# A change to a kernel

A Trainium2 kernel in Tile for eight cores. Each change is traced through the code before it is run; then its result is given, and at the end why.

## The reference

~~~python
import numpy as np
import jax
import jax.numpy as jnp
def _softmax(x, axis=-1):
    return jax.nn.softmax(x, axis=axis)
def _gelu(x):
    return jax.nn.gelu(x, approximate=True)
def _silu(x):
    return jax.nn.silu(x)
def _sigmoid(x):
    return jax.nn.sigmoid(x)
def _layernorm(x, axis=-1, eps=1e-05):
    m = jnp.mean(x, axis=axis, keepdims=True)
    v = jnp.var(x, axis=axis, keepdims=True)
    return (x - m) / jnp.sqrt(v + eps)
def _scatter_add(tgt, idx, src, axis=0):
    return tgt.at[idx].add(src)
def _segment_sum(src, seg, n):
    return jax.ops.segment_sum(src, seg, n)
kernel_name = 'mk_prb_d1_jaxref_r4_b132f3'
def setup_float32(seed: int=0):
    np.random.seed(seed)
    _w = jnp.asarray
    def _L0_attn_setup():
        import jax, jax.numpy as jnp
        import numpy as np
        B, S, HID = (4, 1024, 256)
        H, D = (16, 64)
        EPS = 1e-06
        def _phi(x):
            return jax.nn.elu(x) + 1.0
        key = jax.random.key(0)
        ks = jax.random.split(key, 9)
        sc = 1.0 / np.sqrt(HID)
        return {'x': jax.random.normal(ks[0], (B, S, HID), jnp.float32), 'Wq': jax.random.normal(ks[1], (HID, H * D), jnp.float32) * sc, 'bq': jnp.zeros((H * D,), jnp.float32), 'Wk': jax.random.normal(ks[2], (HID, H * D), jnp.float32) * sc, 'bk': jnp.zeros((H * D,), jnp.float32), 'Wv': jax.random.normal(ks[3], (HID, H * D), jnp.float32) * sc, 'bv': jnp.zeros((H * D,), jnp.float32), 'Wo': jax.random.normal(ks[4], (H * D, HID), jnp.float32) * sc, 'bo': jnp.zeros((HID,), jnp.float32)}
    _L0_attn_in = _L0_attn_setup()
    def _L0_ffn_setup():
        import jax, jax.numpy as jnp
        import numpy as np
        D_MODEL = 256
        DEPTH = 8
        M = 2 ** DEPTH
        N_INTERNAL = M - 1
        B, T = (8, 1024)
        def _leaf_probs(gate):
            BT = gate.shape[0]
            lp = jnp.ones((BT, M), dtype=gate.dtype)
            for level in range(DEPTH):
                n = 2 ** level
                half = M // (2 * n)
                g = gate[:, n - 1:2 * n - 1]
                f = jnp.stack([1.0 - g, g], axis=-1)
                f = jnp.broadcast_to(f[..., None], (BT, n, 2, half))
                lp = lp * f.reshape(BT, M)
            return lp
        key = jax.random.key(0)
        ks = jax.random.split(key, 7)
        x = jax.random.normal(ks[0], (B, T, D_MODEL), dtype=jnp.float32)
        Wq = jax.random.normal(ks[1], (D_MODEL, D_MODEL), dtype=jnp.float32) * 0.02
        routers = jax.random.normal(ks[2], (N_INTERNAL, D_MODEL), dtype=jnp.float32) * 0.02
        leaf_keys = jax.random.normal(ks[3], (M, D_MODEL), dtype=jnp.float32) * 0.02
        leaf_values = jax.random.normal(ks[4], (M, D_MODEL), dtype=jnp.float32) * 0.02
        Wout_w = jax.random.normal(ks[5], (D_MODEL, D_MODEL), dtype=jnp.float32) * 0.02
        Wout_b = jax.random.normal(ks[6], (D_MODEL,), dtype=jnp.float32) * 0.02
        return {'x': x, 'Wq': Wq, 'routers': routers, 'leaf_keys': leaf_keys, 'leaf_values': leaf_values, 'Wout_w': Wout_w, 'Wout_b': Wout_b}
    _L0_ffn_in = _L0_ffn_setup()
    _d = {'L0_attn_x': _L0_attn_in['x'], 'L0_attn_Wq': _L0_attn_in['Wq'], 'L0_attn_bq': _L0_attn_in['bq'], 'L0_attn_Wk': _L0_attn_in['Wk'], 'L0_attn_bk': _L0_attn_in['bk'], 'L0_attn_Wv': _L0_attn_in['Wv'], 'L0_attn_bv': _L0_attn_in['bv'], 'L0_attn_Wo': _L0_attn_in['Wo'], 'L0_attn_bo': _L0_attn_in['bo'], 'L0_ffn_Wq': _L0_ffn_in['Wq'], 'L0_ffn_routers': _L0_ffn_in['routers'], 'L0_ffn_leaf_keys': _L0_ffn_in['leaf_keys'], 'L0_ffn_leaf_values': _L0_ffn_in['leaf_values'], 'L0_ffn_Wout_w': _L0_ffn_in['Wout_w'], 'L0_ffn_Wout_b': _L0_ffn_in['Wout_b']}
    _x0 = _d['L0_attn_x']
    _d['L0_attn_x'] = jax.random.normal(jax.random.fold_in(jax.random.key(0), 1), (4, 2048, 256), dtype=_x0.dtype)
    del _x0
    return _d
def reference_float32(L0_attn_x, L0_attn_Wq, L0_attn_bq, L0_attn_Wk, L0_attn_bk, L0_attn_Wv, L0_attn_bv, L0_attn_Wo, L0_attn_bo, L0_ffn_Wq, L0_ffn_routers, L0_ffn_leaf_keys, L0_ffn_leaf_values, L0_ffn_Wout_w, L0_ffn_Wout_b):
    def _L0_attn_ref(x, Wq, bq, Wk, bk, Wv, bv, Wo, bo):
        import jax, jax.numpy as jnp
        import numpy as np
        B, S, HID = (4, 1024, 256)
        H, D = (16, 64)
        EPS = 1e-06
        def _phi(x):
            return jax.nn.elu(x) + 1.0
        bs, n, _ = x.shape
        Q = _phi((x @ Wq + bq).reshape(bs, n, H, D)).transpose(1, 0, 2, 3)
        K = _phi((x @ Wk + bk).reshape(bs, n, H, D)).transpose(1, 0, 2, 3)
        V = (x @ Wv + bv).reshape(bs, n, H, D).transpose(1, 0, 2, 3)
        KV0 = jnp.zeros((bs, H, D, D), x.dtype)
        Ks0 = jnp.zeros((bs, H, D), x.dtype)
        def step(carry, qkv):
            KV, Ks = carry
            qi, ki, vi = qkv
            KV = KV + jnp.einsum('bhd,bhe->bhde', ki, vi)
            Ks = Ks + ki
            num = jnp.einsum('bhd,bhde->bhe', qi, KV)
            den = jnp.einsum('bhd,bhd->bh', qi, Ks)
            return ((KV, Ks), num / (den[..., None] + EPS))
        _, out = jax.lax.scan(step, (KV0, Ks0), (Q, K, V))
        out = out.transpose(1, 0, 2, 3).reshape(bs, n, H * D)
        return out @ Wo + bo
    def _L0_ffn_ref(x, Wq, routers, leaf_keys, leaf_values, Wout_w, Wout_b):
        import jax, jax.numpy as jnp
        import numpy as np
        D_MODEL = 256
        DEPTH = 8
        M = 2 ** DEPTH
        N_INTERNAL = M - 1
        B, T = (8, 1024)
        def _leaf_probs(gate):
            BT = gate.shape[0]
            lp = jnp.ones((BT, M), dtype=gate.dtype)
            for level in range(DEPTH):
                n = 2 ** level
                half = M // (2 * n)
                g = gate[:, n - 1:2 * n - 1]
                f = jnp.stack([1.0 - g, g], axis=-1)
                f = jnp.broadcast_to(f[..., None], (BT, n, 2, half))
                lp = lp * f.reshape(BT, M)
            return lp
        Bv, Tv, d = x.shape
        q = jnp.einsum('btd,ed->bte', x, Wq)
        q_flat = q.reshape(Bv * Tv, d)
        gate = jax.nn.sigmoid(q_flat @ routers.T)
        leaf_prob = _leaf_probs(gate)
        ret = (leaf_prob @ leaf_values).reshape(Bv, Tv, d)
        return jnp.einsum('btd,ed->bte', ret, Wout_w) + Wout_b
    x = L0_attn_x
    xn = _layernorm(x, axis=-1)
    x = x + _L0_attn_ref(xn, L0_attn_Wq, L0_attn_bq, L0_attn_Wk, L0_attn_bk, L0_attn_Wv, L0_attn_bv, L0_attn_Wo, L0_attn_bo) + _L0_ffn_ref(xn, L0_ffn_Wq, L0_ffn_routers, L0_ffn_leaf_keys, L0_ffn_leaf_values, L0_ffn_Wout_w, L0_ffn_Wout_b)
    return x
_drawn_inputs = setup_float32
def setup_float32(seed=0):
    import zlib
    import numpy as np
    out = dict(_drawn_inputs(seed))
    spreads = {'L0_attn_bq': (0.0, 0.8),
     'L0_attn_bk': (0.0, 0.8),
     'L0_attn_bv': (0.0, 0.1),
     'L0_attn_bo': (0.0, 0.1)}
    factors = {'L0_attn_Wq': 6.16,
     'L0_attn_Wk': 3.405,
     'L0_ffn_Wq': 8.0,
     'L0_ffn_routers': 8.0,
     'L0_ffn_leaf_values': 8.0,
     'L0_ffn_Wout_w': 8.0,
     'L0_ffn_Wout_b': 2.793}
    for name, (base, spread) in spreads.items():
        noise = np.random.default_rng([zlib.crc32(name.encode()), seed]).standard_normal(out[name].shape)
        drawn = base * np.exp(spread * noise) if base else spread * noise
        out[name] = jnp.asarray(drawn.astype(out[name].dtype))
    for name, factor in factors.items():
        out[name] = (out[name] * factor).astype(out[name].dtype)
    return out
def setup_inputs():
    return {k: jnp.asarray(v).astype(jnp.bfloat16) for k, v in setup_float32(0).items()}
def reference(**inputs):
    out = reference_float32(**{k: v.astype(jnp.float32) for k, v in inputs.items()})
    return jax.tree.map(lambda v: v.astype(jnp.bfloat16), out)
~~~

## The kernel

This version passes the check below. Lines that stand in the diff are not repeated here, as marked.

~~~python
# ... lines 1 to 4 stand in the diff
from concourse.libnrt import get_dma_mask_from_physical, logical_to_physical_core_id
BF = mybir.dt.bfloat16
F32 = mybir.dt.float32
ACTF = mybir.ActivationFunctionType
ALU = mybir.AluOpType
EPS_LN = 1e-5
# ... lines 11 to 16 stand in the diff
    base = arm.logical - arm.logical % 8
    phys = logical_to_physical_core_id(base + rank, arm.node_id_4)
    return phys % 8, arm.pa.rid, get_dma_mask_from_physical(int(arm) % 128, phys)
def kernel(tc, ins, outs):
    nc = tc.nc
# ... lines 22 to 129 stand in the diff
                psf = ps[:].rearrange("p a b -> p (a b)")
# ... lines 131 to 146 stand in the diff
                ptk = pt.tile([128, 8, 128], BF, name="ptk", tag="pt")
                for t in range(8):
# ... lines 149 to 169 stand in the diff
                    pid, rid, m = _peer(arm, r + 1)
                    cc.remote_dma(Rst[:], Sb[:, NCH - 1, :, :], remote_sem=cc.sems[0], pid=pid,
                                  routing_id=rid, dma_engine_mask=m)
                else:
# ... lines 174 to 315 stand in the diff
~~~

## The check

Each version is built for the chip and then run in the instruction-level simulator with its race detector on. The run must end, and the outputs must be finite and agree with the reference within bounds. A version can fail by a data race, a semaphore race, a deadlock, NaN or inf, wrong values, a read of memory that it has not written, or a refusal by the build. The simulator fills memory that was never written with NaN and refuses most reads of bytes that still belong to an earlier tile. Tile gives a tile its slot at its first write; tiles of one tag take their slots in the order in which the code first writes them, while other ready work may be reordered; a deadlock over slots is found when the kernel is built.

## Change 1, to the kernel above

~~~diff
--- before.py
+++ after.py
@@ -1,4 +1,3 @@
-import numpy as np
 import concourse.bass as bass
 import concourse.tile as tile
 from concourse import mybir
@@ -11,6 +10,7 @@
 EPS_DEN = 1e-6
 NCH = 8
 NARM = 128
+GROUPS = [(0, 2), (2, 4), (4, 6), (6, 7), (7, 8)]
 def input_shard_spec():
     return {"L0_attn_x": (("core_a", "core_b"), "hbm", None)}
 def _peer(arm, rank):
@@ -22,108 +22,115 @@
     x = ins["L0_attn_x"]
     out = outs[0]
     outv = out.rearrange("b (h c p) f -> (b h) p c f", h=2, c=NCH, p=128)
-    ident_np = np.eye(128, dtype=np.float32)
-    mask_np = np.triu(np.ones((128, 128), np.float32))
-    ident_d = nc.inline_tensor(ident_np, name="ident_f32")
-    mask_d = nc.inline_tensor(mask_np, name="mask_f32")
+    row = lambda b: b.rearrange("(o n) -> o n", o=1)
     with (
         tc.sbuf_pool(name="sb", bufs=1) as sb,
-        tc.sbuf_pool(name="wk", bufs=2) as wk,
-        tc.psum_pool(name="pmm", bufs=2) as pmm,
-        tc.psum_pool(name="pnum", bufs=1) as pnum,
+        tc.sbuf_pool(name="wk", bufs=3) as wk,
+        tc.psum_pool(name="pbig", bufs=3) as pbig,
         tc.psum_pool(name="pt", bufs=2) as pt,
     ):
         X = sb.tile([128, NCH, 256], BF, name="X")
         xv = x.rearrange("b (c p) f -> p (b c) f", p=128)
-        ident = sb.tile([128, 128], BF, name="ident")
-        mask = sb.tile([128, 8, 128], BF, name="mask")
-        Wk = sb.tile([128, 2, 1024], BF, name="Wk")
-        Wv = sb.tile([128, 2, 1024], BF, name="Wv")
-        Wq = sb.tile([128, 2, 1024], BF, name="Wq")
+        W = {n: sb.tile([128, 2, 1024], BF, name="W" + n) for n in "kvq"}
+        R = {n: sb.tile([128, 1024], BF, name="R" + n) for n in "kvq"}
         Wo = sb.tile([128, 8, 256], BF, name="Wo")
-        rk = sb.tile([128, 1024], BF, name="rk")
-        rv = sb.tile([128, 1024], BF, name="rv")
-        rq = sb.tile([128, 1024], BF, name="rq")
         FWq = sb.tile([128, 2, 256], BF, name="FWq")
         RT_n = sb.tile([128, 2, 256], BF, name="RT_n")
         LV = sb.tile([128, 2, 256], BF, name="LV")
         WO2 = sb.tile([128, 2, 256], BF, name="WO2")
         b1 = sb.tile([128, 256], BF, name="b1")
         b2 = sb.tile([128, 256], BF, name="b2")
-        wkd = ins["L0_attn_Wk"]
-        wvd = ins["L0_attn_Wv"]
-        wqd = ins["L0_attn_Wq"]
+        ident = sb.tile([128, 128], BF, name="ident")
+        mask = sb.tile([128, 2, 4, 128], BF, name="mask")
+        neg1 = sb.tile([128, 1], F32, name="neg1")
+        epsln = sb.tile([128, 1], F32, name="epsln")
+        junk = sb.tile([128, 1], F32, name="junk")
+        Rst = sb.tile([128, 8, 65], BF, name="Rst")
+        XN = sb.tile([128, NCH, 256], BF, name="XN")
+        Vx = sb.tile([128, NCH, 16, 65], BF, name="Vx")
+        nc.sync.dma_start(out=X[:, 0:2, :], in_=xv[:, 0:2, :])
+        nc.scalar.dma_start(out=X[:, 2:4, :], in_=xv[:, 2:4, :])
+        nc.sync.dma_start(out=X[:, 4:6, :], in_=xv[:, 4:6, :])
+        nc.scalar.dma_start(out=X[:, 6:8, :], in_=xv[:, 6:8, :])
+        nc.vector.memset(neg1[:], -1.0)
+        nc.vector.memset(epsln[:], EPS_LN)
+        nc.vector.memset(XN[:, :, 0:1], 1.0)
+        nc.vector.memset(RT_n[:, 1, :], 0.0)
+        nc.vector.memset(R["k"][0:1, :], -1.0)
+        nc.scalar.activation(out=junk[:], in_=epsln[:], func=ACTF.Sqrt, bias=epsln[:])
+        nc.gpsimd.memset(ident[:], 1.0)
+        nc.gpsimd.affine_select(out=ident[:], in_=ident[:], pattern=[[1, 128]], compare_op=ALU.is_equal,
+                                fill=0.0, base=0, channel_multiplier=-1)
+        def load_w(n, eng):
+            w, b = ins["L0_attn_W" + n], ins["L0_attn_b" + n]
+            eng.dma_start(out=W[n][1:128, 0, :], in_=w[1:128, :])
+            eng.dma_start(out=W[n][:, 1, :], in_=w[128:256, :])
+            eng.dma_start(out=W[n][0:1, 0, :], in_=row(b))
+            eng.dma_start(out=R[n][1:128, :], in_=w[0:1, :].to_broadcast([127, 1024]))
         kv = lambda w: w.rearrange("(k p) n -> p k n", p=128)
-        nc.gpsimd.dma_start(out=ident[:], in_=ident_d[:, :])
-        for q in range(4):
-            nc.sync.dma_start(out=X[:, 2 * q:2 * q + 2, :], in_=xv[:, 2 * q:2 * q + 2, :])
-        nc.scalar.dma_start(out=Wk[:], in_=kv(wkd))
-        nc.scalar.dma_start(out=rk[:], in_=wkd[255:256, :].to_broadcast([128, 1024]))
-        nc.scalar.dma_start(out=Wv[:], in_=kv(wvd))
-        nc.scalar.dma_start(out=rv[:], in_=wvd[255:256, :].to_broadcast([128, 1024]))
-        nc.sync.dma_start(out=FWq[:], in_=kv(ins["L0_ffn_Wq"]))
+        load_w("k", nc.sync)
+        nc.gpsimd.dma_start(out=FWq[:], in_=kv(ins["L0_ffn_Wq"]))
         rt = ins["L0_ffn_routers"]
-        nc.vector.memset(RT_n[:, 1, :], 0.0)
-        nc.sync.dma_start(out=RT_n[:, 0, :], in_=rt[0:128, :])
-        nc.sync.dma_start(out=RT_n[0:127, 1, :], in_=rt[128:255, :])
+        nc.gpsimd.dma_start(out=RT_n[:, 0, :], in_=rt[0:128, :])
+        nc.gpsimd.dma_start(out=RT_n[0:127, 1, :], in_=rt[128:255, :])
+        nc.gpsimd.memset(R["v"][0:1, :], 0.0)
+        nc.gpsimd.memset(R["q"][0:1, :], -1.0)
+        load_w("v", nc.sync)
         nc.sync.dma_start(out=LV[:], in_=kv(ins["L0_ffn_leaf_values"]))
         nc.sync.dma_start(out=WO2[:], in_=kv(ins["L0_ffn_Wout_w"]))
-        row = lambda b: b.rearrange("(o n) -> o n", o=1)
         nc.sync.dma_start(out=b1[:], in_=row(ins["L0_attn_bo"]).to_broadcast([128, 256]))
         nc.sync.dma_start(out=b2[:], in_=row(ins["L0_ffn_Wout_b"]).to_broadcast([128, 256]))
-        nc.sync.dma_start(out=Wq[:], in_=kv(wqd))
-        nc.sync.dma_start(out=rq[:], in_=wqd[255:256, :].to_broadcast([128, 1024]))
+        load_w("q", nc.sync)
         nc.sync.dma_start(out=Wo[:], in_=ins["L0_attn_Wo"].rearrange("(t p) n -> p t n", p=128))
-        mask1 = sb.tile([128, 128], BF, name="mask1")
-        nc.gpsimd.dma_start(out=mask1[:], in_=mask_d[:, :])
-        neg1 = sb.tile([128, 1], F32, name="neg1")
-        nc.vector.memset(neg1[:], -1.0)
-        epsln = sb.tile([128, 1], F32, name="epsln")
-        nc.vector.memset(epsln[:], EPS_LN)
-        Rst = sb.tile([128, 8, 65], BF, name="Rst")
         nc.gpsimd.memset(Rst[:], 0.0)
-        land = [sb.tile([128, 8, 2, 256], BF, name=f"land{g}") for g in range(4)]
+        nc.gpsimd.memset(Vx[:, :, :, 64:65], 1.0)
+        nc.gpsimd.memset(mask[:], 1.0)
+        nc.gpsimd.affine_select(out=mask[:], in_=mask[:], pattern=[[0, 2], [0, 4], [1, 128]], compare_op=ALU.is_ge,
+                                fill=0.0, base=0, channel_multiplier=-1)
+        land = [sb.tile([128, 8, b - a, 256], BF, name=f"land{g}") for g, (a, b) in enumerate(GROUPS)]
         with tc.collective(replica_groups=[list(range(8))],
-                           shared_outs=[Rst[:]] + [l[:] for l in land], sems=5) as cc:
-            XN = sb.tile([128, NCH, 256], BF, name="XN")
+                           shared_outs=[Rst[:]] + [l[:] for l in land], sems=1 + len(GROUPS)) as cc:
             xnT = sb.tile([128, 2, 1024], BF, name="xnT")
-            nc.vector.memset(XN[:, :, 255:256], 1.0)
-            st = sb.tile([128, NCH, 6], F32, name="st")
+            st6 = sb.tile([128, NCH, 6], F32, name="st6")
             mv = sb.tile([128, NCH, 2], F32, name="mv")
             rs = sb.tile([128, NCH], F32, name="rs")
-            for q in range(4):
+            def ln_a(q):
                 for c in (2 * q, 2 * q + 1):
-                    nc.vector.bn_stats(out=st[:, c, :], in_=X[:, c, :])
-                    nc.vector.bn_aggr(out=mv[:, c, :], in_=st[:, c, :])
-                nc.scalar.activation(out=rs[:, 2 * q:2 * q + 2], in_=mv[:, 2 * q:2 * q + 2, 1], func=ACTF.Sqrt, bias=epsln[:])
+                    nc.vector.bn_stats(out=st6[:, c, :], in_=X[:, c, :])
+                    nc.vector.bn_aggr(out=mv[:, c, :], in_=st6[:, c, :])
+                nc.scalar.activation(out=rs[:, 2 * q:2 * q + 2], in_=mv[:, 2 * q:2 * q + 2, 1], func=ACTF.Sqrt,
+                                     bias=epsln[:])
+            def ln_b(q):
                 nc.vector.reciprocal(rs[:, 2 * q:2 * q + 2], rs[:, 2 * q:2 * q + 2])
-                for c in (2 * q, 2 * q + 1):
-                    nc.vector.tensor_scalar(out=XN[:, c, 0:255], in0=X[:, c, 0:255],
-                                            scalar1=mv[:, c, 0:1], scalar2=rs[:, c:c + 1],
-                                            op0=ALU.subtract, op1=ALU.mult)
+                for c, eng in ((2 * q, nc.vector), (2 * q + 1, nc.vector)):
+                    eng.tensor_scalar(out=XN[:, c, 1:256], in0=X[:, c, 1:256],
+                                      scalar1=mv[:, c, 0:1], scalar2=rs[:, c:c + 1],
+                                      op0=ALU.subtract, op1=ALU.mult)
                 ptx = pt.tile([128, 2, 2, 128], BF, name="ptx", tag="pt")
                 for k in range(2):
                     for ci in range(2):
                         nc.tensor.transpose(ptx[:, k, ci, :], XN[:, 2 * q + ci, k * 128:(k + 1) * 128], ident[:])
                 nc.scalar.copy(xnT[:, :, q * 256:(q + 1) * 256], ptx[:].rearrange("p k c t -> p k (c t)"))
-            def prep_w(W, r, bias_ap, name, plus1):
-                nc.vector.tensor_tensor(out=W[:], in0=W[:], in1=r[:].unsqueeze(1).to_broadcast([128, 2, 1024]), op=ALU.subtract)
-                brow = sb.tile([1, 1024], BF, name="brow" + name)
-                nc.gpsimd.dma_start(out=brow[:], in_=row(bias_ap))
-                if plus1:
-                    nc.vector.tensor_scalar_add(brow[:], brow[:], 1.0)
-                nc.gpsimd.dma_start(out=W[127:128, 1, :], in_=brow[:])
-            prep_w(Wk, rk, ins["L0_attn_bk"], "k", True)
-            prep_w(Wv, rv, ins["L0_attn_bv"], "v", False)
-            Vx = sb.tile([128, NCH, 16, 65], BF, name="Vx")
-            nc.gpsimd.memset(Vx[:, :, :, 64:65], 1.0)
+            ln_a(0)
+            ln_a(1)
+            ln_b(0)
+            ln_a(2)
+            ln_b(1)
+            ln_a(3)
+            nc.scalar.activation(out=junk[:], in_=neg1[:], func=ACTF.Exp, bias=neg1[:])
+            ln_b(2)
+            ln_b(3)
+            def prep_w(n):
+                nc.vector.tensor_tensor(out=W[n][:], in0=W[n][:],
+                                        in1=R[n][:].unsqueeze(1).to_broadcast([128, 2, 1024]), op=ALU.subtract)
+            prep_w("k")
             KT = sb.tile([128, 8, 1024], BF, name="KT")
             QT = sb.tile([128, 8, 1024], BF, name="QT")
-            def proj(W, dst, t):
-                ps = pmm.tile([128, 2, 512], F32, name="psj", tag="pmm")
+            def proj(w, dst, t):
+                ps = pbig.tile([128, 2, 512], F32, name="psj", tag="big")
                 for half in range(2):
                     for k in range(2):
-                        nc.tensor.matmul(ps[:, half, :], lhsT=W[:, k, t * 128:(t + 1) * 128],
+                        nc.tensor.matmul(ps[:, half, :], lhsT=w[:, k, t * 128:(t + 1) * 128],
                                          rhs=xnT[:, k, half * 512:(half + 1) * 512],
                                          start=(k == 0), stop=(k == 1))
                 e = wk.tile([128, 1024], BF, name="e")
@@ -131,16 +138,83 @@
                 nc.scalar.activation(out=e[:], in_=psf, func=ACTF.Exp, bias=neg1[:])
                 nc.vector.scalar_tensor_tensor(out=dst[:, t, :], in0=e[:], scalar=1.0, in1=psf,
                                                op0=ALU.min, op1=ALU.max)
+            fq = sb.tile([128, 2, 256], BF, name="fq")
+            f0 = sb.tile([128, 2], F32, name="f0")
+            def transpose_w(src, name):
+                p = pt.tile([128, 2, 2, 128], BF, name="pw", tag="pt")
+                for k in range(2):
+                    for m in range(2):
+                        nc.tensor.transpose(p[:, k, m, :], src[:, m, k * 128:(k + 1) * 128], ident[:])
+                d = sb.tile([128, 2, 256], BF, name=name)
+                nc.vector.tensor_copy(d[:], p[:].rearrange("p k m n -> p k (m n)"))
+                return d
+            G = sb.tile([128, 2, 256], BF, name="G")
+            P = sb.tile([128, 2, 256], BF, name="P")
+            bs = sb.tile([128, 256], F32, name="bs")
+            ff = {}
+            def ffn_g1():
+                nc.vector.tensor_copy(f0[:], FWq[:, :, 0])
+                for k in range(2):
+                    nc.vector.tensor_scalar(out=fq[:, k, :], in0=FWq[:, k, :], scalar1=f0[:, k:k + 1], scalar2=None,
+                                            op0=ALU.subtract)
+                ff["rtT"] = transpose_w(RT_n, "rtT")
+            def ffn_g2():
+                pg = pt.tile([128, 2, 256], F32, name="pg", tag="pt")
+                for cb in range(2):
+                    for k in range(2):
+                        nc.tensor.matmul(pg[:, cb, :], lhsT=fq[:, k, cb * 128:(cb + 1) * 128], rhs=ff["rtT"][:, k, :],
+                                         start=(k == 0), stop=(k == 1))
+                nc.vector.tensor_copy(G[:], pg[:])
+            def ffn_p1():
+                ff["lvT"] = transpose_w(LV, "lvT")
+                ff["woT"] = transpose_w(WO2, "woT")
+            def ffn_p2():
+                nc.vector.tensor_tensor(out=bs[:], in0=b1[:], in1=b2[:], op=ALU.add)
+                nc.vector.tensor_scalar_mul(bs[:], bs[:], 1.0 / 256)
+                pp = pt.tile([128, 2, 256], F32, name="pp", tag="pt")
+                for mb in range(2):
+                    for k in range(2):
+                        nc.tensor.matmul(pp[:, mb, :], lhsT=ff["lvT"][:, k, mb * 128:(mb + 1) * 128],
+                                         rhs=ff["woT"][:, k, :], start=(k == 0), stop=(k == 1))
+                nc.vector.scalar_tensor_tensor(out=P[:], in0=pp[:], scalar=1.0 / 256,
+                                               in1=bs[:].unsqueeze(1).to_broadcast([128, 2, 256]),
+                                               op0=ALU.mult, op1=ALU.add)
+            T = sb.tile([128, NCH, 256], F32, name="T")
+            def gates(cp):
+                pz = pt.tile([128, 2, 256], F32, name="pz", tag="pt")
+                for ci in range(2):
+                    c = 2 * cp + ci
+                    for k in range(2):
+                        nc.tensor.matmul(pz[:, ci, :], lhsT=xnT[:, k, c * 128:(c + 1) * 128], rhs=G[:, k, :],
+                                         start=(k == 0), stop=(k == 1))
+                nc.scalar.activation(out=T[:, 2 * cp:2 * cp + 2, :], in_=pz[:], func=ACTF.Tanh, scale=0.5)
+            lp = [sb.tile([128, NCH, 1 << l], BF, name=f"lp{l}") for l in range(9)]
+            nc.gpsimd.memset(lp[0][:], 1.0)
+            def tree(l):
+                n = 1 << l
+                nv = lp[l + 1][:].rearrange("p c (n two) -> p c n two", two=2)
+                nc.vector.scalar_tensor_tensor(out=nv[:, :, :, 1], in0=T[:, :, n - 1:2 * n - 1], scalar=1.0,
+                                               in1=lp[l][:], op0=ALU.add, op1=ALU.mult)
+                nc.vector.scalar_tensor_tensor(out=nv[:, :, :, 0], in0=lp[l][:], scalar=2.0,
+                                               in1=nv[:, :, :, 1], op0=ALU.mult, op1=ALU.subtract)
+            lpT = sb.tile([128, 2, 1024], BF, name="lpT")
+            def lptr(cp):
+                pl = pt.tile([128, 2, 2, 128], BF, name="pl", tag="pt")
+                for k in range(2):
+                    for ci in range(2):
+                        nc.tensor.transpose(pl[:, k, ci, :], lp[8][:, 2 * cp + ci, k * 128:(k + 1) * 128], ident[:])
+                nc.vector.tensor_copy(lpT[:, :, cp * 256:(cp + 1) * 256], pl[:].rearrange("p k c t -> p k (c t)"))
             for t in range(8):
-                proj(Wk, KT, t)
-            for c in range(NCH):
-                ps = pmm.tile([128, 2, 512], F32, name="psv", tag="pmm")
-                for half in range(2):
-                    for k in range(2):
-                        nc.tensor.matmul(ps[:, half, :], lhsT=xnT[:, k, c * 128:(c + 1) * 128],
-                                         rhs=Wv[:, k, half * 512:(half + 1) * 512],
-                                         start=(k == 0), stop=(k == 1))
-                nc.scalar.copy(Vx[:, c, :, 0:64], ps[:].rearrange("p a (h e) -> p (a h) e", e=64))
+                proj(W["k"], KT, t)
+                if t == 1:
+                    prep_w("v")
+                    ffn_g1()
+                if t == 3:
+                    ffn_g2()
+                if t == 5:
+                    ffn_p1()
+                if t == 7:
+                    ffn_p2()
             Sb = sb.tile([128, NCH, 8, 65], BF, name="Sb")
             Sf = [sb.tile([128, 8, 65], F32, name=f"Sf{i}") for i in range(2)]
             for c in range(NCH):
@@ -149,21 +223,34 @@
                     nc.tensor.transpose(ptk[:, t, :], KT[:, t, c * 128:(c + 1) * 128], ident[:])
                 kt = wk.tile([128, 8, 128], BF, name="kt")
                 nc.vector.tensor_copy(kt[:], ptk[:])
-                pst = pnum.tile([128, 2, 512], F32, name="pst", tag="pnum")
-                psv = pst[:, :, 0:260].rearrange("p a (b e) -> p a b e", e=65)
+                ps = pbig.tile([128, 2, 512], F32, name="psv", tag="big")
+                for half in range(2):
+                    for k in range(2):
+                        nc.tensor.matmul(ps[:, half, :], lhsT=xnT[:, k, c * 128:(c + 1) * 128],
+                                         rhs=W["v"][:, k, half * 512:(half + 1) * 512],
+                                         start=(k == 0), stop=(k == 1))
+                nc.scalar.copy(Vx[:, c, :, 0:64], ps[:].rearrange("p a (h e) -> p (a h) e", e=64))
+                if c < 4:
+                    gates(c)
+                if c == 6:
+                    prep_w("q")
+                if c >= 4:
+                    tree(2 * (c - 4))
+                    tree(2 * (c - 4) + 1)
+                pst = pbig.tile([128, 2, 512], F32, name="pst", tag="big")
+                psv_ = pst[:, :, 0:260].rearrange("p a (b e) -> p a b e", e=65)
                 for t in range(8):
                     for par in range(2):
-                        nc.tensor.matmul(psv[par * 64:(par + 1) * 64, t // 4, t % 4, :],
+                        nc.tensor.matmul(psv_[par * 64:(par + 1) * 64, t // 4, t % 4, :],
                                          lhsT=kt[:, t, par * 64:(par + 1) * 64],
                                          rhs=Vx[:, c, 2 * t + par, :], start=True, stop=True)
-                cur, prev = Sf[c % 2], Sf[(c + 1) % 2]
-                curv = cur[:].rearrange("p (a b) e -> p a b e", a=2)
-                prevv = prev[:].rearrange("p (a b) e -> p a b e", a=2)
+                curv = Sf[c % 2][:].rearrange("p (a b) e -> p a b e", a=2)
+                prevv = Sf[(c + 1) % 2][:].rearrange("p (a b) e -> p a b e", a=2)
                 if c == 0:
-                    nc.vector.tensor_copy(curv, psv)
+                    nc.vector.tensor_copy(curv, psv_)
                 else:
-                    nc.vector.tensor_tensor(out=curv, in0=psv, in1=prevv, op=ALU.add)
-                nc.gpsimd.tensor_copy(Sb[:, c, :, :], cur[:])
+                    nc.vector.tensor_tensor(out=curv, in0=psv_, in1=prevv, op=ALU.add)
+                nc.gpsimd.tensor_copy(Sb[:, c, :, :], Sf[c % 2][:])
             for arm in tc.SwitchCoreId([mybir.EngineType.Pool], n=NARM):
                 r = arm.logical % 8
                 if r % 2 == 0:
@@ -174,142 +261,116 @@
                     src = logical_to_physical_core_id(arm.logical - 1, arm.node_id_4)
                     m = get_dma_mask_from_physical(src, int(arm) % 128)
                     cc.wait_inc(cc.sems[0], bin(m).count("1"), acquire=[Rst[:]])
-            prep_w(Wq, rq, ins["L0_attn_bq"], "q", True)
             for t in range(8):
-                proj(Wq, QT, t)
-            fq = sb.tile([128, 2, 256], BF, name="fq")
-            f255 = sb.tile([128, 2], F32, name="f255")
-            nc.vector.tensor_copy(f255[:], FWq[:, :, 255])
-            for k in range(2):
-                nc.vector.tensor_scalar(out=fq[:, k, :], in0=FWq[:, k, :], scalar1=f255[:, k:k + 1], scalar2=None,
-                                        op0=ALU.subtract)
-            def transpose_w(src, name):
-                p = pt.tile([128, 2, 2, 128], BF, name="pw", tag="pt")
-                for k in range(2):
-                    for m in range(2):
-                        nc.tensor.transpose(p[:, k, m, :], src[:, m, k * 128:(k + 1) * 128], ident[:])
-                d = sb.tile([128, 2, 256], BF, name=name)
-                nc.vector.tensor_copy(d[:], p[:].rearrange("p k m n -> p k (m n)"))
-                return d
-            rtT = transpose_w(RT_n, "rtT")
-            lvT = transpose_w(LV, "lvT")
-            woT = transpose_w(WO2, "woT")
-            G = sb.tile([128, 2, 256], BF, name="G")
-            P = sb.tile([128, 2, 256], BF, name="P")
-            bs = sb.tile([128, 256], F32, name="bs")
-            nc.vector.tensor_tensor(out=bs[:], in0=b1[:], in1=b2[:], op=ALU.add)
-            nc.vector.tensor_scalar_mul(bs[:], bs[:], 1.0 / 256)
-            pg = pt.tile([128, 2, 256], F32, name="pg", tag="pt")
-            for cb in range(2):
-                for k in range(2):
-                    nc.tensor.matmul(pg[:, cb, :], lhsT=fq[:, k, cb * 128:(cb + 1) * 128], rhs=rtT[:, k, :],
-                                     start=(k == 0), stop=(k == 1))
-            nc.vector.tensor_copy(G[:], pg[:])
-            pp = pt.tile([128, 2, 256], F32, name="pp", tag="pt")
-            for mb in range(2):
-                for k in range(2):
-                    nc.tensor.matmul(pp[:, mb, :], lhsT=lvT[:, k, mb * 128:(mb + 1) * 128], rhs=woT[:, k, :],
-                                     start=(k == 0), stop=(k == 1))
-            nc.vector.scalar_tensor_tensor(out=P[:], in0=pp[:], scalar=1.0 / 256,
-                                           in1=bs[:].unsqueeze(1).to_broadcast([128, 2, 256]),
-                                           op0=ALU.mult, op1=ALU.add)
-            T = sb.tile([128, NCH, 256], F32, name="T")
-            for cp in range(4):
-                pz = pt.tile([128, 2, 256], F32, name="pz", tag="pt")
-                for ci in range(2):
-                    c = 2 * cp + ci
-                    for k in range(2):
-                        nc.tensor.matmul(pz[:, ci, :], lhsT=xnT[:, k, c * 128:(c + 1) * 128], rhs=G[:, k, :],
-                                         start=(k == 0), stop=(k == 1))
-                nc.scalar.activation(out=T[:, 2 * cp:2 * cp + 2, :], in_=pz[:], func=ACTF.Tanh, scale=0.5)
-            lp = [sb.tile([128, NCH, 1 << l], BF, name=f"lp{l}") for l in range(9)]
-            nc.vector.memset(lp[0][:], 1.0)
-            for l in range(8):
-                n = 1 << l
-                nv = lp[l + 1][:].rearrange("p c (n two) -> p c n two", two=2)
-                nc.vector.scalar_tensor_tensor(out=nv[:, :, :, 1], in0=T[:, :, n - 1:2 * n - 1], scalar=1.0,
-                                               in1=lp[l][:], op0=ALU.add, op1=ALU.mult)
-                nc.vector.scalar_tensor_tensor(out=nv[:, :, :, 0], in0=lp[l][:], scalar=2.0,
-                                               in1=nv[:, :, :, 1], op0=ALU.mult, op1=ALU.subtract)
-            lpT = sb.tile([128, 2, 1024], BF, name="lpT")
-            for cp in range(4):
-                pl = pt.tile([128, 2, 2, 128], BF, name="pl", tag="pt")
-                for k in range(2):
-                    for ci in range(2):
-                        nc.tensor.transpose(pl[:, k, ci, :], lp[8][:, 2 * cp + ci, k * 128:(k + 1) * 128], ident[:])
-                nc.vector.tensor_copy(lpT[:, :, cp * 256:(cp + 1) * 256], pl[:].rearrange("p k c t -> p k (c t)"))
-            for h in range(8):
-                nc.gpsimd.tensor_copy(mask[:, h, :], mask1[:])
+                proj(W["q"], QT, t)
+                if 1 <= t <= 4:
+                    lptr(t - 1)
             SP = sb.tile([128, NCH, 8, 65], BF, name="SP")
-            nc.vector.tensor_copy(SP[:, 0], Rst[:])
-            for c in range(1, NCH):
-                nc.vector.tensor_tensor(out=SP[:, c], in0=Sb[:, c - 1], in1=Rst[:], op=ALU.add)
+            def mk_sp(c):
+                if c == 0:
+                    nc.vector.tensor_copy(SP[:, 0], Rst[:])
+                else:
+                    nc.vector.tensor_tensor(out=SP[:, c], in0=Sb[:, c - 1], in1=Rst[:], op=ALU.add)
             F = sb.tile([128, NCH, 256], BF, name="F")
-            for c in range(NCH):
-                cs = slice(c * 128, (c + 1) * 128)
-                On = wk.tile([128, 16, 64], BF, name="On")
-                for g in range(2):
-                    pa = pmm.tile([128, 2, 4, 128], F32, name="pa", tag="pmm")
-                    for p in range(4):
-                        t = 4 * g + p
-                        for par in range(2):
-                            rows = slice(par * 64, par * 64 + 64)
-                            nc.tensor.matmul(pa[:, par, p, :], lhsT=KT[rows, t, cs], rhs=QT[rows, t, cs],
-                                             start=True, stop=True)
-                    am = wk.tile([128, 2, 4, 128], BF, name="am")
-                    if g == 0:
-                        nc.vector.tensor_tensor(out=am[:].rearrange("p a b i -> p (a b) i"),
-                                                in0=pa[:].rearrange("p a b i -> p (a b) i"), in1=mask[:], op=ALU.mult)
-                    else:
-                        nc.scalar.copy(am[:], pa[:])
-                        amf = am[:].rearrange("p a b i -> p (a b) i")
-                        nc.gpsimd.affine_select(out=amf, in_=amf, pattern=[[0, 8], [1, 128]], compare_op=ALU.is_ge,
-                                                fill=0.0, base=0, channel_multiplier=-1)
-                    pn = pnum.tile([128, 2, 512], F32, name="pn", tag="pnum")
-                    pnv = pn[:, :, 0:260].rearrange("p a (b e) -> p a b e", e=65)
-                    for p in range(4):
-                        t = 4 * g + p
-                        for par in range(2):
-                            rows = slice(par * 64, par * 64 + 64)
-                            nc.tensor.matmul(pnv[:, par, p, :], lhsT=QT[rows, t, cs], rhs=SP[rows, c, t, :],
-                                             start=(p == 0), stop=False)
-                    for p in range(4):
-                        t = 4 * g + p
-                        for par in range(2):
-                            nc.tensor.matmul(pnv[:, par, p, :], lhsT=am[:, par, p, :], rhs=Vx[:, c, 2 * t + par, :],
-                                             start=False, stop=(p == 3))
-                    rden = wk.tile([128, 2, 4], F32, name="rden")
-                    nc.vector.tensor_scalar_add(rden[:], pnv[:, :, :, 64], EPS_DEN)
-                    nc.vector.reciprocal(rden[:], rden[:])
-                    nc.vector.tensor_tensor(
-                        out=On[:, 8 * g:8 * g + 8, :].rearrange("p (b a) e -> p a b e", a=2),
-                        in0=pnv[:, :, :, 0:64], in1=rden[:].unsqueeze(3).to_broadcast([128, 2, 4, 64]), op=ALU.mult)
+            AM, ON, OT = {}, {}, {}
+            cs = lambda c: slice(c * 128, (c + 1) * 128)
+            def scores(u):
+                c, g = divmod(u, 2)
+                pa = pbig.tile([128, 2, 4, 128], F32, name="pa", tag="big")
+                for p in range(4):
+                    t = 4 * g + p
+                    for par in range(2):
+                        rows = slice(par * 64, par * 64 + 64)
+                        nc.tensor.matmul(pa[:, par, p, :], lhsT=KT[rows, t, cs(c)], rhs=QT[rows, t, cs(c)],
+                                         start=True, stop=True)
+                am = wk.tile([128, 2, 4, 128], BF, name="am")
+                if g == 0:
+                    nc.vector.tensor_tensor(out=am[:], in0=pa[:], in1=mask[:], op=ALU.mult)
+                else:
+                    nc.scalar.copy(am[:], pa[:])
+                    nc.gpsimd.affine_select(out=am[:], in_=am[:], pattern=[[0, 2], [0, 4], [1, 128]],
+                                            compare_op=ALU.is_ge, fill=0.0, base=0, channel_multiplier=-1)
+                AM[u] = am
+            def inter(u):
+                c, g = divmod(u, 2)
+                p_ = pbig.tile([128, 2, 512], F32, name="pn", tag="big")
+                v = p_[:, :, 0:260].rearrange("p a (b e) -> p a b e", e=65)
+                for p in range(4):
+                    t = 4 * g + p
+                    for par in range(2):
+                        rows = slice(par * 64, par * 64 + 64)
+                        nc.tensor.matmul(v[:, par, p, :], lhsT=QT[rows, t, cs(c)], rhs=SP[rows, c, t, :],
+                                         start=(p == 0), stop=False)
+                return v
+            def intra(u, v):
+                c, g = divmod(u, 2)
+                am = AM.pop(u)
+                if g == 0:
+                    ON[c] = wk.tile([128, 16, 64], BF, name="On")
+                On = ON[c]
+                for p in range(4):
+                    t = 4 * g + p
+                    for par in range(2):
+                        nc.tensor.matmul(v[:, par, p, :], lhsT=am[:, par, p, :], rhs=Vx[:, c, 2 * t + par, :],
+                                         start=False, stop=(p == 3))
+                rden = wk.tile([128, 2, 4], F32, name="rden")
+                nc.vector.tensor_scalar_add(rden[:], v[:, :, :, 64], EPS_DEN)
+                nc.vector.reciprocal(rden[:], rden[:])
+                nc.vector.tensor_tensor(
+                    out=On[:, 8 * g:8 * g + 8, :].rearrange("p (b a) e -> p a b e", a=2),
+                    in0=v[:, :, :, 0:64], in1=rden[:].unsqueeze(3).to_broadcast([128, 2, 4, 64]), op=ALU.mult)
+            def otr(c):
+                On = ON.pop(c)
                 po = pt.tile([128, 8, 128], BF, name="po", tag="pt")
                 Of = On[:].rearrange("p (t a) e -> p t (a e)", a=2)
                 for t in range(8):
                     nc.tensor.transpose(po[:, t, :], Of[:, t, :], ident[:])
                 ot = wk.tile([128, 8, 128], BF, name="ot")
                 nc.scalar.copy(ot[:], po[:])
+                OT[c] = ot
+            def outproj(c):
+                ot = OT.pop(c)
                 pf = pt.tile([128, 256], F32, name="pf", tag="pt")
                 for k in range(2):
-                    nc.tensor.matmul(pf[:], lhsT=lpT[:, k, cs], rhs=P[:, k, :], start=(k == 0), stop=False)
+                    nc.tensor.matmul(pf[:], lhsT=lpT[:, k, cs(c)], rhs=P[:, k, :], start=(k == 0), stop=False)
                 for t in range(8):
                     nc.tensor.matmul(pf[:], lhsT=ot[:, t, :], rhs=Wo[:, t, :], start=False, stop=(t == 7))
                 nc.vector.tensor_tensor(out=F[:, c, :], in0=pf[:], in1=X[:, c, :], op=ALU.add)
-                if c % 2 == 1:
-                    g = c // 2
+            def send(c):
+                for g, (a, b) in enumerate(GROUPS):
+                    if b != c + 1:
+                        continue
                     for arm in tc.SwitchCoreId([mybir.EngineType.Pool, mybir.EngineType.SP], n=NARM):
                         r = arm.logical % 8
                         if r:
                             pid, rid, m = _peer(arm, 0)
-                            cc.remote_dma(land[g][:, r, :, :], F[:, c - 1:c + 1, :], remote_sem=cc.sems[1 + g],
+                            cc.remote_dma(land[g][:, r, :, :], F[:, a:b, :], remote_sem=cc.sems[1 + g],
                                           pid=pid, routing_id=rid, dma_engine_mask=m)
                         else:
                             tot = 0
                             for s in range(1, 8):
                                 sp = logical_to_physical_core_id(arm.logical + s, arm.node_id_4)
                                 tot += bin(get_dma_mask_from_physical(sp, int(arm) % 128)).count("1")
-                            nc.sync.dma_start(out=outv[0, :, c - 1:c + 1, :], in_=F[:, c - 1:c + 1, :])
+                            nc.sync.dma_start(out=outv[0, :, a:b, :], in_=F[:, a:b, :])
                             cc.wait_inc(cc.sems[1 + g], tot, acquire=[land[g][:]])
-                            for s in range(1, 8):
-                                nc.sync.dma_start(out=outv[s, :, c - 1:c + 1, :], in_=land[g][:, s, :, :])
+                            for d in range(a, b):
+                                nc.sync.dma_start(out=outv[1:8, :, d, :].rearrange("s p f -> p s f"),
+                                                  in_=land[g][:, 1:8, d - a, :])
+            scores(0)
+            mk_sp(0)
+            for u in range(2 * NCH):
+                c, g = divmod(u, 2)
+                if u < 2 * NCH - 1:
+                    scores(u + 1)
+                if g == 0 and c < NCH - 1:
+                    mk_sp(c + 1)
+                v = inter(u)
+                if c and g == 0:
+                    otr(c - 1)
+                if c and g == 1:
+                    outproj(c - 1)
+                    send(c - 1)
+                intra(u, v)
+            otr(NCH - 1)
+            outproj(NCH - 1)
+            send(NCH - 1)
~~~

### Trace

1. Hunks in order.
- `GROUPS` is new: four sends become five.
- Setup: identity and mask come from `affine_select`. W, R and Rst are filled early, and of XN and Vx only XN column 0 and Vx column 64. The dropped column moves from 255 to 0. Pool `pbig` (3 slots of 2 banks) replaces `pmm` and `pnum`. `wk` goes to 3 buffers, and `sems` becomes `1 + len(GROUPS)`.
- The layernorm is split into `ln_a` and `ln_b`; `prep_w` loses its bias-row DMA.
- FFN helpers move up and are interleaved with the K projection and the state loop; V projection moves into the state loop.
- The last phase is pipelined as `scores`, `inter`, `intra`, `otr`, `outproj`, `send`.

2. PSUM space. `pbig` tiles are [128,2,512] F32, 4 KiB, so 3 × 2 = 6 banks. `pt` tiles are at most 2 KiB, so 2 banks. The total is 8, exactly what the Trainium skill gives for PSUM.

3. SBUF, in bytes per partition.
- X 4096, W 12288, R 6144, Wo 4096, four FFN weights 4096, b1 and b2 1024, ident 256, mask 2048, three one-column tiles 96 and Rst 1056 make 35200.
- XN 4096, Vx 16640, land 32768, xnT 4096, statistics 288 and KT with QT 32768 bring 125856.
- `wk` holds e, kt, am, On and ot at 3 × 2048 each, 30720, plus rden 96: 156672.
- fq 1024, f0 32, three transposed weights 3072, G and P 2048, bs 1024, T 8192, lp 8192 and lpT 4096 bring 184352.
- Sb 8320, Sf 4160, SP 8320 and F 4096 bring 209248.
- The SBUF page of the Trainium skill puts about 208 KiB, 212992, in reach. It fits, with about 3,600 left.

4. Tag order in `big`, last phase. The first writes run pa0, pa1, pn0, pa2, pn1, pa3. pa2 takes pa0's slot, which frees when am0 has been made; pn1 takes pa1's; pa3 takes pn0's, freed by `intra(0)`, written before `scores(3)` is needed. `AM` holds at most two of three slots. `On` for c is written in `intra(2c)`, and `otr(c-1)` precedes it. At u = 15 no `scores` is issued. No cycle appears. In the state loop, ptk, psv, pz and pst each release to a reader written directly after them.

5. Accumulation bits. `inter` uses `start=(p == 0)` with `par` choosing the bank. p = 1 to 3 find cleared bits and overwrite; `intra` then adds. Can a later start clear them? `scores(u + 1)` writes another tile, hence other banks. In `pg`, the start for cb = 1 comes after the cb = 0 group has ended. The two row halves of `scores` write different banks through `par`. This holds.

6. Masks and new operands. `ident` keeps j - p == 0; `mask` keeps i - p >= 0, which is key position at most query position. `affine_select` acts on SBUF only. `nc.vector.tensor_tensor(out=am[:], in0=pa[:], in1=mask[:]` has one PSUM input. `scalar_tensor_tensor` in `proj` has one PSUM input as well. Legal.

7. Written before read. XN column 0 comes from `memset(XN[:, :, 0:1], 1.0)` and 1:256 from `ln_b`. `RT_n[127, 1]` keeps the memset zero. W's row 0 comes from `row(b)` and rows 1:128 from the second DMA; R has row 0 by memset and 1:128 by the 127-row broadcast. `prep_w("v")` at t = 1 precedes the V projection; `prep_w("q")` at c = 6 precedes `proj(W["q"]`. `gates` finish at c = 3 and `tree(0)` starts at c = 4; `lp[8]` is made at c = 7, before `lptr`. All bytes are written.

8. Sends. `GROUPS` ends at b = 2, 4, 6, 7, 8, so `send(1)`, `send(3)`, `send(5)`, `send(6)` and `send(7)` fire once each, on `sems[1]` to `sems[5]`, each with its own land tile. Six semaphores are asked for. Core 0 waits for the summed mask bits of seven senders with `acquire=[land[g][:]]` before its stores from `land[g]`. The store for d writes `outv[1:8, :, d, :]` from index d - a. Shapes agree: 128 × 7 × 256. No sender waits on core 0's wait, so no hang shows.

9. The algebra of the dropped column. Normalised rows sum to zero, so x·W equals the sum over c >= 1 of xn_c (w_c - w_0), with slot 0 free to carry the bias. In FFN, `fq` subtracts column 0 from every column; slot 0 becomes f0 - f0 = 0, which removes the constant 1. Correct there.

10. The same for attention. The layout is W[p, k] = w[128k + p]. `prep_w` subtracts `R[n][:].unsqueeze(1).to_broadcast([128, 2, 1024])`, the same R[p] for k = 0 and k = 1.
- p = 5, k = 0: w[5] - w[0]. Right.
- p = 5, k = 1: w[133] - w[0]. Right.
- p = 0, k = 0: b - (-1) = b + 1 for k and q, b - 0 for v. Right.
- p = 0, k = 1: this is w[128], loaded by `W[n][:, 1, :], in_=w[128:256, :]`. It needs w[128] - w[0]. It gets w[128] + 1 for k and q, and w[128] for v.

Is row 128 repaired anywhere? The old code subtracted a full 128-row R and overwrote only `W[127:128, 1, :]` afterwards. The new `prep_w` is one instruction and nothing later writes W. So row 128 is wrong in all three projections.

11. Size of the error. Every K and Q preactivation gains xn_128 · (1 + w_0), of spread near 1 and shared by all 64 features of a head, against spreads near 3.4 for K and 6.2 for Q. V gains xn_128 · w_0, about 0.06 against 1. The shared term on K weights positions by xn_128 and does not average away: it shifts each head's mean by roughly 0.5 · wv[128] / 1.9, about 0.016, as large as the real key-value correlation, about 0.01. Through Wo, whose gain is about 2, that is near 0.03 at late positions, and 0.1 or more at early ones, where few positions are averaged. The residual x has spread 1, so the whole output is off by some percent, well above bf16 rounding. The bounds are not printed, so a loose bound could let it through.

12. Weighing. Slots, banks, semaphores and writes close. One fault is certain on every schedule: R's partition 0 serves both k slices, so weight row 128 gets +1 or 0 in place of -w[0]. It gives finite numbers. The forecast is wrong values, with some doubt left to the width of the bounds.

Verdict before the run: it gives wrong values (chance of passing: 22 in 100).

### Result

The version gave wrong values.

~~~text
AssertionError: relative error 6.279020e-02 > 2e-2
assert 0.0627902044457171 < 0.02
~~~

## Trying a fix

Step 10 found this fault: W partition 0 of slice 1, weight row 128, misses the subtraction of `w[0]`. The relative error 6.279020e-02 against 2e-2 fits step 11's estimate. R's partition 0 must hold `w[0]` for slice 1 and the bias offset only for slice 0.

~~~diff
--- before.py
+++ after.py
@@ -57,5 +57,4 @@
         nc.vector.memset(XN[:, :, 0:1], 1.0)
         nc.vector.memset(RT_n[:, 1, :], 0.0)
-        nc.vector.memset(R["k"][0:1, :], -1.0)
         nc.scalar.activation(out=junk[:], in_=epsln[:], func=ACTF.Sqrt, bias=epsln[:])
         nc.gpsimd.memset(ident[:], 1.0)
@@ -67,5 +66,5 @@
             eng.dma_start(out=W[n][:, 1, :], in_=w[128:256, :])
             eng.dma_start(out=W[n][0:1, 0, :], in_=row(b))
-            eng.dma_start(out=R[n][1:128, :], in_=w[0:1, :].to_broadcast([127, 1024]))
+            eng.dma_start(out=R[n][:], in_=w[0:1, :].to_broadcast([128, 1024]))
         kv = lambda w: w.rearrange("(k p) n -> p k n", p=128)
         load_w("k", nc.sync)
@@ -74,6 +73,4 @@
         nc.gpsimd.dma_start(out=RT_n[:, 0, :], in_=rt[0:128, :])
         nc.gpsimd.dma_start(out=RT_n[0:127, 1, :], in_=rt[128:255, :])
-        nc.gpsimd.memset(R["v"][0:1, :], 0.0)
-        nc.gpsimd.memset(R["q"][0:1, :], -1.0)
         load_w("v", nc.sync)
         nc.sync.dma_start(out=LV[:], in_=kv(ins["L0_ffn_leaf_values"]))
@@ -122,6 +119,7 @@
             ln_b(3)
             def prep_w(n):
-                nc.vector.tensor_tensor(out=W[n][:], in0=W[n][:],
-                                        in1=R[n][:].unsqueeze(1).to_broadcast([128, 2, 1024]), op=ALU.subtract)
+                nc.vector.tensor_tensor(out=W[n][:, 1, :], in0=W[n][:, 1, :], in1=R[n][:], op=ALU.subtract)
+                nc.vector.memset(R[n][0:1, :], 0.0 if n == "v" else -1.0)
+                nc.vector.tensor_tensor(out=W[n][:, 0, :], in0=W[n][:, 0, :], in1=R[n][:], op=ALU.subtract)
             prep_w("k")
             KT = sb.tile([128, 8, 1024], BF, name="KT")
~~~

Slice 1 now subtracts `w[0]` on all 128 partitions, row 128 included. The memset then sets partition 0 to -1 or 0, and slice 0 yields b + 1 or b there. Tile orders the memset between the two reads of R. No tile or slot is added, so the spare bytes remain. The remaining risk is a second fault hidden by the value error, such as a rounding margin; the rest of the trace makes that unlikely. Chance of passing: 88 in 100.

The patched version passed the check.

The run confirms the cause and the cure: with slice 1 subtracting the true `w[0]` on every partition, the values come within the bound. The patched version was not run on a chip. The patch keeps the move of the dropped column to 0. It gives up the single subtraction per projection and the early memsets: each `prep_w` now runs two subtractions with a memset ordered between them. The printed code shows no second place to mend.

## Why change 1 failed

One `R[n]`, broadcast over both k slices, gives a partition the same subtrahend in each, so a value meant for the bias row alone also reaches the weight row that shares its partition. That rule comes from the code. In the kernel before the change, `rk`, `rv` and `rq` were full broadcasts of row 255, and the bias overwrote only its own row afterwards.

A chip would compute the same wrong weights: this is arithmetic in the code, not a checker rule.

The trace in hindsight. The forecast was right, by step 10, which worked p = 0, k = 1 by hand. Step 9 is sound: `fq` is a subtraction over whole rows, so FFN is untouched.

Step 3's totals recount correctly to 35200, 125856, 156672, 184352 and 209248. Step 7's "All bytes are written" holds, as does step 8's count of six semaphores. One detail of step 7 is false: rows 1:128 of `W[n][:, 0, :]` come from the first DMA of `load_w`, while the second fills the k = 1 slice. Its conclusion is not affected.

Step 11 calls the whole gain `xn_128 · (1 + w_0)` shared by the 64 features of a head, but only its `xn_128` part is shared: `w_0` differs from feature to feature. Its sizes were estimates, and its doubt that "a loose bound could let it through" is settled: the error is about three times the bound. Steps 4, 5 and 8 (slots, accumulation bits, sends) concern code that the patched version leaves alone and that passes the check.

To carry over. When a correction folds a special row into an operand broadcast over several weight blocks, evaluate the special partition in every block, not only in the one that holds the special row.
